# A change to a kernel

A Trainium2 kernel in raw Bass. Each change is traced through the code before it is run; then its result is given, and at the end why.

## The inputs

From the reference program:

~~~python
kernel_name = 'mk_lm_tower_d1_tok_ids768_r4_3e7bb3'
~~~

The reference program's inputs, by name, type and shape:

~~~text
x: int32 [64, 128]
fside_BSS_adj_cooc: float32 [64, 128, 128]
itok_BS_1_30519: int32 [64, 128]
fside_BSS_adj_het: float32 [64, 128, 128]
itok_BS_0_30521: int32 [64, 128]
fside_BSS_adj_isg: float32 [64, 128, 128]
itok_BS_1_30520: int32 [64, 128]
L0_tok_word_emb: float32 [30522, 192]
L0_tok_pos_emb: float32 [128, 192]
L0_tok_W_cooc: float32 [16, 192]
L0_tok_b_cooc: float32 [16]
L0_tok_W_het: float32 [16, 192]
L0_tok_b_het: float32 [16]
L0_tok_W_isg: float32 [16, 192]
L0_tok_b_isg: float32 [16]
L0_tok_W_proj: float32 [192, 240]
L0_tok_b_proj: float32 [192]
L0_tok_ln_gamma: float32 [192]
L0_tok_ln_beta: float32 [192]
L0_attn_w1: float32 [16, 3]
L0_attn_b1: float32 [16]
L0_attn_w2: float32 [16, 16]
L0_attn_b2: float32 [16]
L0_attn_w3: float32 [192, 16]
L0_attn_b3: float32 [192]
L0_attn_freq: float32 [16]
L0_attn_deltas_abs: float32 [192]
L0_attn_bias: float32 [192]
L0_ffn_Wr: float32 [8, 192]
L0_ffn_Wi: float32 [8, 768, 192]
L0_ffn_bi: float32 [8, 768]
L0_ffn_Wo: float32 [8, 192, 768]
L0_ffn_bo: float32 [8, 192]
~~~

## The kernel

This version passes the check below. Parts that the changes do not touch are left out, as marked.

~~~python
from contextlib import ExitStack
import concourse.bass as bass
from concourse import mybir
B, S, D = 64, 128, 192
V = 30522
GRAPHS, GD = 3, 16
E, F = 8, 768
D0 = 128
D1 = D - D0
PG = D1 + GRAPHS * GD
Q = 4
NQ = B // Q
# ... lines 13 to 18 left out
TS = 256
NT = (2 * B * S + E * (TS - 1)) // TS
NC = NT * TS // 128
CC = 8
# ... lines 23 to 28 stand in the diff
W3 = 3
WB = 2
# ... lines 31 to 37 left out
NFFT = 2 * S
EPS_TOK, EPS_LN = 1e-12, 1e-5
# ... lines 40 to 43 left out
MAGIC = 12582912.0
SPARE = TS
def tower(nc, t, out):
# ... lines 47 to 49 left out
    with ctx:
        def sb(name, shape, dt=fp32):
            return ctx.enter_context(nc.sbuf_tensor(name, shape, dt))
        def sem(name):
            return ctx.enter_context(nc.semaphore(name))
        def repeat(ap, at, n):
            dims = [list(d) for d in ap.ap]
            dims.insert(at, [0, n])
            return bass.AP(tensor=ap.tensor, offset=ap.offset, ap=dims)
# ... lines 59 to 63 left out
        def after(eng, semaphore, value):
            if not isinstance(value, int) or value > 0:
                eng.wait_ge(semaphore, value)
        def steps(eng, n, body, first=1, last=0):
            for it in range(first):
                body(it)
            with eng.Fori(first, n - last) as it:
                body(it)
            for it in range(n - last, n):
                body(it)
# ... lines 74 to 81 left out
        ident = sb("ident", [128, 128])
# ... lines 83 to 85 left out
        zero_f = sb("zero_f", [128, 2, D])
        iota_f = sb("iota_f", [128, 256])
# ... lines 88 to 95 stand in the diff
        posb = sb("posb", [128, D])
        scale_shift = sb("scale_shift", [128, 2 * D])
        gamma, beta = scale_shift[:, 0:D], scale_shift[:, D:2 * D]
        wg = sb("wg", [128, 2, GRAPHS, 128])
        gbias = sb("gbias", [128, 1])
# ... lines 101 to 103 left out
        filt = sb("filt", [128, 2, 4])
        net = sb("net", [16, 16 + D + 3 + 16 + S])
        w2T, w3T, net_cols = net[:, 0:16], net[:, 16:16 + D], net[:, 16 + D:19 + D]
        w1T, net_z = net[0:3, 19 + D:35 + D], net[0:3, 35 + D:35 + D + S]
        kT = sb("kT", [128, 2, NFFT])
        emb_g = sb("emb_g", [128, 2, Q, D])
        ev_g = sb("ev_g", [128, 2, GRAPHS, Q, D])
        adj_s = sb("adj_s", [128, 2, GRAPHS, Q, 128])
        gt_s = sb("gt_s", [128, 2, KG])
        xt0 = sb("xt0", [128, 2, Q * 128])
        xt1 = sb("xt1", [128, 2, Q * 128])
        ys = sb("ys", [128, 2, Q, D])
        start = ys[:, :, :, :].rearrange("p a b d -> p (a b d)")
        pos, bproj = start[:, 0:D], start[:, D:2 * D]
        posT0, posT1 = start[:, 2 * D:2 * D + 128], start[0:D1, 2 * D + 128:2 * D + 256]
        dec = start[:, 2 * D + 256:2 * D + 512].rearrange("p (c t) -> p c t", c=2)
        sinb = start[0:16, 2 * D + 512:2 * D + 1152].rearrange("p (n t) -> p n t", n=5)
# ... lines 121 to 133 stand in the diff
        xrow = U_room[:, 0:B * XROW // 2].bitcast(bf16).rearrange("p (b x) -> p b x", b=B)
        old_adj = adj_s[:, :, :, :, :].rearrange("p a j q h -> p (a j q h)")
# ... lines 136 to 191 left out
        bank = [ctx.enter_context(nc.psum_tensor(f"bank{i}", [128, 512], fp32)) for i in range(8)]
        loaded = sem("loaded")
        ids_in = sem("ids_in")
        cast_done = sem("cast_done")
        filt_step = sem("filt_step")
        filt_in = sem("filt_in")
        filt_arg = sem("filt_arg")
        kpad_stored = sem("kpad_stored")
        kready = sem("kready")
        dec_done = sem("dec_done")
        pos_done = sem("pos_done")
# ... lines 203 to 214 stand in the diff
        gt_ready = sem("gt_ready")
        gfeat = sem("gfeat")
        gfeat_ready = sem("gfeat_ready")
        proj = sem("proj")
        proj_read = sem("proj_read")
        ln_ready = sem("ln_ready")
        rows_done = sem("rows_done")
# ... lines 222 to 225 left out
        w_out = sem("w_out")
# ... lines 227 to 260 left out
        biased = sem("biased")
        yo_ready = sem("yo_ready")
# ... lines 263 to 268 stand in the diff
        @block.sync
        def _(sp):
            n = [0]
            def load(dst, src):
                n[0] += 1
                sp.dma_start(dst, src).then_inc(loaded, 16)
            sp.dma_start(ids_i[:, :, :], t["ids"].rearrange("p (j b) -> p j b", j=1 + GRAPHS)).then_inc(ids_in, 16)
# ... lines 276 to 295 left out
            def load_adj(i, p):
                for j in range(GRAPHS):
                    sp.dma_start(adj_s[:, p, j, :, :].rearrange("p r h -> p (r h)"),
                                 t["adj"][j][bass.ds(i * Q, Q), :, :].rearrange("b (c r) h -> (b c) (r h)", r=Q)).then_inc(adj_in[p], 16)
            def load_expert(e):
                sp.dma_start(wst[:, :], t["wsrc"][bass.ds(e, 1), :, :].rearrange("e p x -> p (e x)")).then_inc(w_in, 16)
                bi, bo = parts(blob)[2], parts(blob)[5]
# ... lines 303 to 318 stand in the diff
            sp.wait_ge(kpad_stored, 32)
# ... lines 320 to 326 stand in the diff
            with sp.Fori(1, NCH // RING) as it:
                for s in range(RING):
                    sp.wait_ge(turned, it * RING + s + 1 - RING)
                    load_toep(it * RING + s, s)
            def store_rows(g):
                sp.dma_start(out_rows[bass.ds(g * GRP, GRP), :, :].rearrange("b s d -> s b d"),
                             Hs[:, bass.ds(g * GRP, GRP), :]).then_inc(h_out, 16)
                sp.wait_ge(wts_done, g + 1)
                sp.sem_inc(sp_turn, 1)
                sp.wait_ge(lo_done, QG * (g + 1))
                sp.sem_inc(sp_turn, 1)
                sp.dma_start(xtab_d[bass.ds(g * (GRP * S), GRP * S), :].rearrange("(b s) x -> s b x", s=S),
                             xrow_f[:, bass.ds(g * GRP, GRP), :]).then_inc(xrow_out, 16)
            sp.wait_ge(cast_done, 1)
# ... lines 341 to 357 left out
            def reload(it):
                for w in range(WB):
# ... lines 360 to 367 left out
                    with sp.Else():
                        sp.sem_inc(wi_in[w], 16)
                    sp.wait_ge(biased, q - WB + 1)
                    sp.sem_inc(sp_turn, 1)
                    with sp.If(e != held):
                        load_down(e, w)
                    with sp.Else():
                        sp.sem_inc(wo_in[w], 16)
# ... lines 376 to 380 left out
                sp.wait_ge(scat[h], 16 * NT)
        @block.gpsimd
        def _(pool):
            def gathers(i):
                p = i % 2
                after(pool, emb_t, i - 1)
# ... lines 387 to 397 stand in the diff
            def low(i, p):
                pool.wait_ge(ln_done, i + 1)
                after(pool, xn_t, i - 1)
                pool.sem_inc(pool_turn, 1)
                nc.gpsimd.tensor_copy(xn1[:, p, :].rearrange("p (b d) -> p b d", b=Q), xn[:, p, :, D0:D]).then_inc(xn1_ready, 1)
# ... lines 403 to 405 left out
                nc.gpsimd.tensor_tensor(xrow[:, b, D + D1:2 * D], xn[:, p, :, 0:D0], xrow[:, b, 0:D0], ALU.subtract).then_inc(lo_done, 1)
# ... lines 407 to 415 left out
            def add_rows(q):
# ... lines 417 to 419 left out
                for h in range(2):
                    pool.indirect_dma_start(out, bass.IndirectOffsetOnAxis(ap=id_s[:, 2 * q + h:2 * q + h + 1], axis=0), yo[:, q % RX, h, :], None,
                                            compute_op=ALU.add).then_inc(scat[h], 16)
            pool.wait_ge(xrow_out, 16 * NG)
            pool.wait_ge(w_out, 16 * E)
# ... lines 425 to 433 left out
            for q in range(NT - 2, NT):
                add_rows(q)
# ... lines 436 to 480 stand in the diff
                for j in range(GRAPHS):
                    for c in range(2):
# ... lines 483 to 507 stand in the diff
                pe.wait_ge(turned, c + 1)
                for k in range(CC):
                    n = 2 if k < CC - 1 else 1
                    last = mm(bank[6 + s % 2][:, k * B:(k + n) * B], tp[:, s % 2, k, :],
                              Ut[:, bass.ds(c * CC + k, n), :].rearrange("p c b -> p (c b)"), start=True, stop=True)
# ... lines 513 to 598 left out
            def down_tile(q):
                it, w = q // WB, q % W3
                hi, lo = parts(wbuf[q % WB])[3:5]
# ... lines 602 to 604 left out
                for h in range(2):
                    ps = bank[5 + w][:, h * D:(h + 1) * D]
# ... lines 607 to 619 left out
                    down_tile(q - 1)
            down_tile(NT - 1)
# ... lines 622 to 687 stand in the diff
                for s in range(RING):
                    turn(it, s)
            def row_parts(i, p):
                after(act, xn_t, i - 1)
                after(act, lo_done, i - 1)
                for b in range(Q):
                    last = f(xn[:, p, b, :], Hs[:, bass.ds(i * Q + b, 1), :].rearrange("p b d -> p (b d)"), ACT.Identity,
                             scale=ln3[:, 0, bass.ds(i * Q + b, 1)], bias=ln3[:, 1, bass.ds(i * Q + b, 1)])
                last.then_inc(ln_done, 1)
                act.wait_ge(ln_done, i + 1)
                f(xrow[:, bass.ds(i * Q, Q), 0:D], xn[:, p, :, :], ACT.Copy).then_inc(hi_done, 1)
            def turned_parts(i, p):
# ... lines 700 to 702 left out
                f(xnT1[:, p, :], bank[2][:, 0:2 * 128], ACT.Copy).then_inc(xnT_ready, 1)
# ... lines 704 to 731 left out
            def hidden(q, w):
                bi = parts(wbuf[q % WB])[2]
                for c in range(0, FC, 2):
                    act.wait_ge(up, FC // 2 * q + c // 2 + 1)
                    for d in (c, c + 1):
                        ps = bank[2 + c // 2][:, (d % 2) * TS:(d % 2 + 1) * TS]
# ... lines 738 to 744 left out
        def _(dve):
            v = nc.vector
            fence = dve.drain
            dve.wait_ge(loaded, 16 * N_LOADS)
# ... lines 749 to 755 left out
            v.memset(mean_w[:, :], 0.0)
            for h in range(2):
# ... lines 758 to 764 stand in the diff
                for c, first in ((0, 0), (1, 128 - D1)):
                    v.memset(wg[first:128, c, j, 0:D1 + j * GD], 0.0)
# ... lines 767 to 776 stand in the diff
                v.tensor_scalar(sinb[:, 1, :], sinb[:, 1, :], MAGIC, None, ALU.subtract)
                src = sinb[:, 0, :]
                if n:
                    dve.wait_ge(filt_in, n)
                for c in (C1, C2, C3):
                    fence()
                    v.scalar_tensor_tensor(sinb[:, 2, :], sinb[:, 1, :], -c, src, ALU.mult, ALU.add)
# ... lines 784 to 803 stand in the diff
                fence()
                v.tensor_scalar(y.bitcast(i32), y.bitcast(i32), -1.0, float(0x5F3759DF), ALU.mult, ALU.add)
                for step in range(3):
                    fence()
                    v.tensor_tensor(t, y, y, ALU.mult)
                    fence()
                    v.tensor_tensor(t, t, x, ALU.mult)
                    fence()
                    v.scalar_tensor_tensor(out_ap if step == 2 else y, t, 1.5, y, ALU.add, ALU.mult)
                fence()
            def aggregate(n):
                fence()
# ... lines 816 to 857 stand in the diff
                dve.wait_ge(conv, c + 1)
                h = Hs[:, :, bass.ds(c * CC, CC)]
                v.tensor_tensor(h, h, bank[6 + s % 2][:, :].rearrange("p (c b) -> p b c", b=B), ALU.add).then_inc(conv_read, 1)
# ... lines 861 to 865 left out
            def row_stats(first, places):
                for b in places:
                    v.bn_stats(stats[:, b, :], Hs[:, bass.ds(first + b, 1), :].rearrange("p b d -> p (b d)"))
# ... lines 869 to 875 stand in the diff
                dve.wait_ge(logits, i + 1)
                lg = bank[3 + s][:, 0:Q * E].rearrange("p (b e) -> p b e", b=Q)
# ... lines 878 to 1010 left out
            def split_hidden(q, w, blocks):
                for c in blocks:
                    dve.wait_ge(gelu, FC // 2 * q + c // 2 + 1)
                    last = v.tensor_tensor(hl[w][:, c:c + 2, :], hf[w][:, c:c + 2, :], hh[w][:, c:c + 2, :], ALU.subtract)
# ... lines 1015 to 1048 left out
    cst = np.concatenate([np.eye(128, dtype=np.float32), (r[:, None] < r[None, :]).astype(np.float32),
                          np.tile(np.arange(256, dtype=np.float32), (128, 1)), np.tile(t[::-1], (128, 1)), r[:, None],
                          (B * S + r[:, None] + 128 * (np.arange(NC) % 2)[None, :]).astype(np.float32),
                          np.ldexp(np.float32(128) + r[:, None], np.concatenate([np.arange(TG) + B * k for k in range(2)])[None, :])
                          .astype(np.float32)], axis=1)
# ... lines 1054 to 1085 left out
~~~

## The check

Each version is built for the chip and then run in the instruction-level simulator with its race detector on. The run must end, and the outputs must be finite and agree with the reference within bounds. A version can fail by a data race, a semaphore race, a deadlock, NaN or inf, wrong values, a read of memory that it has not written, or a refusal by the build. The simulator fills memory that was never written with NaN and refuses most reads of bytes that still belong to an earlier tile.

## Change 1, to the kernel above

~~~diff
--- before.py
+++ after.py
@@ -23,6 +23,21 @@
 NCH = D // CC
 RING = 4
 KG = GRAPHS * Q
+NGQ = NQ // 2
+SETS = 4
+SB = 16
+SR = GRAPHS * SB
+ND = 2 * SR
+TV = 240
+TH = TV // 2
+VROWS = V - 127 * TV
+BU = 4
+NU = ND // BU
+HOTS = 3
+ET = 8
+NE = TV // ET
+EB = 3
+LN_GROUPS = (4, 4, 4, 2, 1, 1)
 QG = 4
 GRP = QG * Q
 NG = NQ // QG
@@ -88,8 +103,14 @@
         iota_r = sb("iota_r", [128, NC, 2], bf16)
         cst = sb("cst", [128, 128 + 128 + 256 + 128 + 1 + NC + 2 * TG])
         powers = cst[:, 641 + NC:641 + NC + 2 * TG].rearrange("p (k g) -> p k g", k=2)
-        mean_w = sb("mean_w", [128, Q])
-        cs = sb("cs", [128, 2, KG])
+        mean_w = sb("mean_w", [128, 2 * SR - Q])
+        csum = sb("csum", [SR, 2, 128])
+        c_set = sb("c_set", [128, SETS, SR])
+        hot_at = sb("hot_at", [128, 3, ND])
+        hot_hi = sb("hot_hi", [128, HOTS, BU, 128])
+        g_far = sb("g_far", [ND, D])
+        gt_far = sb("gt_far", [128, 2, ND])
+        f_far = sb("f_far", [128, 2 * SB])
         ids_i = sb("ids_i", [128, 1 + GRAPHS, B], i32)
         wp0 = sb("wp0", [128, D])
         wp1 = sb("wp1", [PG, D])
@@ -121,13 +142,18 @@
         stats = sb("stats", [128, GRP, 6])
         mv = sb("mv", [128, GRP, 2])
         rs = sb("rs", [128, 3, GRP])
-        ln1 = sb("ln1", [128, Q])
-        ln2 = sb("ln2", [128, 2, 2, Q])
+        mv2 = sb("mv2", [128, GRP, 2])
+        ln1 = sb("ln1", [128, 2, 2, Q])
+        ln2 = sb("ln2", [128, 2, B])
         ln3 = sb("ln3", [128, 2, B])
         Hs = sb("Hs", [128, B, D])
         U_room = sb("U", [128, max(D * B, B * XROW // 2)])
         U = U_room[:, 0:D * B]
         Ut = U.rearrange("p (c b) -> p c b", b=B)
+        C = U[:, 0:TH * ND].rearrange("p (t m) -> p t m", m=ND)
+        far = Hs[:, B // 2:B, :].rearrange("p b d -> p (b d)")
+        E_s = far[:, 0:EB * ET * D].rearrange("p (a t d) -> p a t d", a=EB, t=ET)
+        hot_lo = far[:, EB * ET * D:EB * ET * D + HOTS * BU * TH].rearrange("p (a m t) -> p a m t", a=HOTS, m=BU)
         wst = sb("wst", [128, WE])
         blob = sb("blob", [128, BLOB])
         xrow_f = U_room[:, 0:B * XROW // 2].rearrange("p (b x) -> p b x", b=B)
@@ -203,12 +229,27 @@
         pos_t = sem("pos_t")
         pos_ts = sem("pos_ts")
         adj_in = [sem(f"adj_in{p}") for p in range(2)]
+        summed = sem("summed")
+        adj_used = sem("adj_used")
+        cs_out = sem("cs_out")
+        cturn = sem("cturn")
+        c_ready = sem("c_ready")
+        hots = sem("hots")
+        built = sem("built")
+        evac = sem("evac")
+        e_in = [sem(f"e_in{k}") for k in range(EB)]
+        streamed = sem("streamed")
+        far_out = sem("far_out")
+        far_turn = sem("far_turn")
+        far_t = sem("far_t")
+        far_feat = sem("far_feat")
+        far_ready = sem("far_ready")
+        normed1 = sem("normed1")
+        ln1_ready = sem("ln1_ready")
         emb_in = [sem(f"emb_in{p}") for p in range(2)]
         ev_in = [sem(f"ev_in{p}") for p in range(2)]
         pool_turn = sem("pool_turn")
         sp_turn = sem("sp_turn")
-        colsum = sem("colsum")
-        cs_ready = sem("cs_ready")
         emb_t = sem("emb_t")
         xt_ready = sem("xt_ready")
         gvec = sem("gvec")
@@ -263,6 +304,12 @@
         scat = [sem(f"scat{h}") for h in range(2)]
         block = ctx.enter_context(nc.Block())
         N_LOADS = 16
+        def set_quad(n):
+            return (NGQ, 0, NGQ + 4, 4)[n // 4] + n % 4
+        def ln_group(i):
+            return next(g for g in range(len(LN_GROUPS)) if i < sum(LN_GROUPS[0:g + 1]))
+        def chunk_loads(s):
+            return sum(3 if r * ET < VROWS < (r + 1) * ET else 2 for r in range(s % EB, s + 1, EB))
         def store_expert(eng, e):
             eng.wait_ge(w_lo, e + 1)
             eng.dma_start(blob_d[bass.ds(e, 1), :, :].rearrange("e p x -> p (e x)"), blob[:, :]).then_inc(w_out, 16)
@@ -303,16 +350,32 @@
                 sp.dma_start(bi, t["bi"][bass.ds(e, 1), :, :].rearrange("e p x -> p (e x)")).then_inc(w_in, 16)
                 sp.dma_start(bo,
                               t["bo"][bass.ds(e, 1), :, :].rearrange("e o x -> o (e x)").to_broadcast([128, D])).then_inc(w_in, 16)
-            load_adj(0, 0)
-            load_adj(1, 1)
-            load_expert(0)
-            with sp.Fori(0, NQ // 2 - 1) as it:
-                for p in range(2):
-                    sp.wait_ge(colsum, 2 * it + p + 1)
-                    load_adj(2 * it + p + 2, p)
-                sp.wait_ge(w_out, 16 * (it + 1))
-                sp.sem_inc(sp_turn, 1)
-                load_expert(it + 1)
+            def load_chunk(s):
+                k, t0 = s % EB, s * ET
+                if s >= EB:
+                    sp.wait_ge(streamed, s - EB + 1)
+                full = 128 if t0 + ET <= VROWS else 127
+                for p0, p1 in ((0, 112), (112, full)):
+                    src = bass.AP(tensor=t["word_emb"].tensor, offset=(p0 * TV + t0) * D, ap=[[TV * D, p1 - p0], [1, ET * D]])
+                    sp.dma_start(E_s[p0:p1, k, :, :].rearrange("p t d -> p (t d)"), src).then_inc(e_in[k], 16)
+                if t0 < VROWS < t0 + ET:
+                    n = VROWS - t0
+                    src = bass.AP(tensor=t["word_emb"].tensor, offset=(127 * TV + t0) * D, ap=[[TV * D, 1], [1, n * D]])
+                    sp.dma_start(E_s[127:128, k, 0:n, :].rearrange("p t d -> p (t d)"), src).then_inc(e_in[k], 16)
+            def next_expert(e):
+                sp.wait_ge(w_out, 16 * e)
+                load_expert(e)
+            for n in range(NQ):
+                if n >= 2:
+                    sp.wait_ge(adj_used, n - 1)
+                load_adj(set_quad(n), n % 2)
+                if n == 7:
+                    load_expert(0)
+            for s in range(NE):
+                load_chunk(s)
+                if s in (2, 7, 12, 17, 21, 25):
+                    next_expert((2, 7, 12, 17, 21, 25).index(s) + 1)
+            next_expert(E - 1)
             sp.wait_ge(kready, 2)
             sp.dma_start(kpad_d[0:D0, :], kT[:, 0, :]).then_inc(kpad_stored, 16)
             sp.dma_start(kpad_d[D0:D, :], kT[0:D1, 1, :]).then_inc(kpad_stored, 16)
@@ -320,7 +383,7 @@
             def load_toep(c, s):
                 src = bass.AP(tensor=kpad_d.tensor, offset=c * (CC * NFFT), ap=[[1, 128], [NFFT, CC], [1, 128]])
                 sp.dma_start(toep[:, s, :, :], src).then_inc(toep_in[s], 16)
-            sp.wait_ge(gvec, NQ)
+            sp.wait_ge(gvec, NGQ)
             for s in range(RING):
                 load_toep(s, s)
             store_expert(sp, E - 1)
@@ -387,11 +450,16 @@
                 for b in range(Q):
                     pool.indirect_dma_start(emb_g[:, p, b, :], None, t["word_emb"],
                                             bass.IndirectOffsetOnAxis(ap=ids_i[:, 0, i * Q + b:i * Q + b + 1], axis=0)).then_inc(emb_in[p], 16)
-                after(pool, gvec, i - 1)
-                for j in range(GRAPHS):
-                    for b in range(Q):
-                        pool.indirect_dma_start(ev_g[:, p, j, b, :], None, t["word_emb"],
-                                                bass.IndirectOffsetOnAxis(ap=ids_i[:, 1 + j, i * Q + b:i * Q + b + 1], axis=0)).then_inc(ev_in[p], 16)
+                if i < NGQ:
+                    after(pool, gvec, i - 1)
+                    for j in range(GRAPHS):
+                        if j == 1:
+                            pool.wait_ge(emb_in[p], 16 * Q * (i // 2 + 1))
+                        if j == 2:
+                            pool.wait_ge(ev_in[p], 16 * (KG * (i // 2) + Q))
+                        for b in range(Q):
+                            pool.indirect_dma_start(ev_g[:, p, j, b, :], None, t["word_emb"],
+                                                    bass.IndirectOffsetOnAxis(ap=ids_i[:, 1 + j, i * Q + b:i * Q + b + 1], axis=0)).then_inc(ev_in[p], 16)
             pool.wait_ge(ids_in, 16)
             for i in range(NQ):
                 gathers(i)
@@ -436,45 +504,53 @@
         @block.tensor
         def _(pe):
             mm = nc.tensor.matmul
-            pe.wait_ge(loaded, 16 * N_LOADS)
-            mm(bank[0][0:16, 0:128], w1T, net_z, start=True, stop=True).then_inc(filt_step, 1)
-            nc.tensor.transpose(bank[1][:, 0:128], pos[:, 0:D0], cst[:, 0:128])
-            nc.tensor.transpose(bank[1][0:D1, 128:256], pos[:, D0:D], cst[:, 0:128]).then_inc(pos_t, 1)
-            pe.wait_ge(pos_ts, 1)
-            mm(bank[2][:, 0:D], posT0[:, :], wp0[:, :], start=True, stop=False)
-            mm(bank[2][:, 0:D], posT1[:, :], wp1[0:D1, :], start=False, stop=True).then_inc(pos_t, 1)
-            pe.wait_ge(filt_in, 1)
-            mm(bank[0][0:16, 128:256], w2T, sinb[:, 3, :], start=True, stop=True).then_inc(filt_step, 1)
-            pe.wait_ge(filt_in, 2)
-            mm(bank[0][:, 256:384], w3T[:, 0:D0], sinb[:, 4, :], start=True, stop=True)
-            mm(bank[0][0:D1, 384:512], w3T[:, D0:D], sinb[:, 4, :], start=True, stop=True).then_inc(filt_step, 1)
-            pe.wait_ge(kready, 2)
-            pe.wait_ge(pos_done, 1)
-            pe.wait_ge(cast_done, 1)
-            def column_means(n, i, p):
-                pe.wait_ge(adj_in[p], 16 * GRAPHS * n)
-                after(pe, cs_ready, i)
-                for j in range(GRAPHS):
-                    k = p * KG + j * Q
-                    for r in range(Q):
-                        last = mm(bank[0][:, k:k + Q], adj_s[:, p, j, r, :], mean_w[:, :], start=r == 0, stop=r == Q - 1)
-                last.then_inc(colsum, 1)
-            def turn_embeddings(it, i, p):
+            def column_sums(k):
+                after(pe, c_ready, k - 1)
+                for n in range(4 * k, 4 * k + 4):
+                    pe.wait_ge(summed, n + 1)
+                    for j in range(GRAPHS):
+                        first = SR - Q - (j * SB + Q * (n % 4))
+                        last = mm(bank[4 + k % 2][0:SR, 0:128], mean_w[:, first:first + SR], adj_s[:, n % 2, j, 0, :],
+                                  start=n % 4 == 0 and j == 0, stop=n % 4 == 3 and j == GRAPHS - 1)
+                    last.then_inc(adj_used, 1)
+            def turn_sums(k):
+                pe.wait_ge(cs_out, k + 1)
+                mm(bank[4 + k % 2][:, 0:SR], csum[:, k % 2, :], ident[0:SR, 0:SR], start=True, stop=True).then_inc(cturn, 1)
+            def build(u):
+                pe.wait_ge(hots, u + 1)
+                after(pe, evac, u - 1)
+                for i in range(BU):
+                    last = mm(bank[6 * (u % 2)][:, i * TH:(i + 1) * TH], hot_hi[:, u % HOTS, i, :], hot_lo[:, u % HOTS, i, :], start=True, stop=True)
+                last.then_inc(built, 1)
+            def stream(s):
+                if s % (NE // 2) == 0:
+                    pe.wait_ge(evac, NU * (2 * s // NE + 1))
+                pe.wait_ge(e_in[s % EB], 16 * chunk_loads(s))
+                for tt in range(ET):
+                    at_t = s * ET + tt
+                    rows = 128 if at_t < VROWS else 127
+                    last = mm(bank[7][0:ND, 0:D], C[0:rows, at_t % TH, :], E_s[0:rows, s % EB, tt, :], start=at_t == 0, stop=at_t == TV - 1)
+                last.then_inc(streamed, 1)
+            def turn_embeddings(i):
+                p = i % 2
                 after(pe, xt_ready, i)
-                pe.wait_ge(emb_in[p], 16 * Q * (it + 1))
+                pe.wait_ge(emb_in[p], 16 * Q * (i // 2 + 1))
                 for b in range(Q):
                     nc.tensor.transpose(bank[1][:, b * 128:(b + 1) * 128], emb_g[:, p, b, 0:D0], ident[:, :])
                     last = nc.tensor.transpose(bank[2][0:D1, b * 128:(b + 1) * 128], emb_g[:, p, b, D0:D], ident[:, :])
                 last.then_inc(emb_t, 1)
-            def graph_vectors(it, i, p):
-                pe.wait_ge(cs_ready, i + 1)
+            def graph_vectors(i):
+                p = i % 2
+                pe.wait_ge(c_ready, 2 if i < 4 else 4)
                 after(pe, gfeat_ready, i)
-                pe.wait_ge(ev_in[p], 16 * KG * (it + 1))
+                pe.wait_ge(ev_in[p], 16 * KG * (i // 2 + 1))
                 for j in range(GRAPHS):
                     for b in range(Q):
                         k = j * Q + b
-                        mm(bank[3][:, k:k + 1], ev_g[:, p, j, b, 0:D0], cs[:, p, k:k + 1], start=True, stop=True)
-                        last = mm(bank[3][:, 16 + k:17 + k], ev_g[:, p, j, b, D - 128:D], cs[:, p, k:k + 1], start=True, stop=True)
+                        c = j * SB + Q * (i % 4) + b
+                        here = c_set[:, 1 if i < 4 else 3, c:c + 1]
+                        mm(bank[3][:, k:k + 1], ev_g[:, p, j, b, 0:D0], here, start=True, stop=True)
+                        last = mm(bank[3][:, 16 + k:17 + k], ev_g[:, p, j, b, D - 128:D], here, start=True, stop=True)
                 last.then_inc(gvec, 1)
             def graph_features(i):
                 pe.wait_ge(gt_ready, i + 1)
@@ -483,25 +559,112 @@
                         last = mm(bank[3][:, 256:256 + Q], wg[:, c, j, :], gt_s[:, c, j * Q:(j + 1) * Q],
                                   start=j == 0 and c == 0, stop=j == GRAPHS - 1 and c == 1)
                 last.then_inc(gfeat, 1)
-            def project(i, p):
-                after(pe, proj_read, i - 1)
+            def project(i):
+                p = i % 2
+                after(pe, proj_read, i)
+                pe.wait_ge(xt_ready, i + 1)
                 pe.wait_ge(gfeat_ready, i + 1)
                 for b in range(Q):
-                    ps = bank[4 + 2 * p + b // 2][:, (b % 2) * D:(b % 2 + 1) * D]
+                    ps = bank[4 + b // 2][:, (b % 2) * D:(b % 2 + 1) * D]
                     mm(ps, xt0[:, p, b * 128:(b + 1) * 128], wp0[:, :], start=True, stop=False)
                     last = mm(ps, xt1[0:PG, p, b * 128:(b + 1) * 128], wp1[:, :], start=False, stop=True)
                 last.then_inc(proj, 1)
-            def pair(it):
-                for p in range(2):
-                    i = 2 * it + p
-                    turn_embeddings(it, i, p)
-                    if not (isinstance(i, int) and i == NQ - 1):
-                        column_means(it + 1 + p, i + 1, 1 - p)
-                    graph_vectors(it, i, p)
-                    graph_features(i)
-                    project(i, p)
-            column_means(1, 0, 0)
-            steps(pe, NQ // 2, pair, last=1)
+            def enter(i):
+                turn_embeddings(i)
+                graph_vectors(i)
+            def far_rows():
+                pe.wait_ge(far_out, 1)
+                for c, first in ((0, 0), (1, D - 128)):
+                    last = nc.tensor.transpose(bank[6][:, c * ND:(c + 1) * ND], g_far[:, first:first + 128], ident[0:ND, 0:ND])
+                last.then_inc(far_turn, 1)
+            def far_features():
+                pe.wait_ge(far_t, 1)
+                for k in range(2):
+                    for j in range(GRAPHS):
+                        for c in range(2):
+                            m = k * SR + j * SB
+                            last = mm(bank[0][:, k * SB:(k + 1) * SB], wg[:, c, j, :], gt_far[:, c, m:m + SB],
+                                      start=j == 0 and c == 0, stop=j == GRAPHS - 1 and c == 1)
+                last.then_inc(far_feat, 1)
+            pe.wait_ge(loaded, 16 * N_LOADS)
+            mm(bank[7][0:16, 0:128], w1T, net_z, start=True, stop=True).then_inc(filt_step, 1)
+            nc.tensor.transpose(bank[1][:, 0:128], pos[:, 0:D0], cst[:, 0:128])
+            nc.tensor.transpose(bank[1][0:D1, 128:256], pos[:, D0:D], cst[:, 0:128]).then_inc(pos_t, 1)
+            pe.wait_ge(cast_done, 1)
+            column_sums(0)
+            pe.wait_ge(pos_ts, 1)
+            mm(bank[2][:, 0:D], posT0[:, :], wp0[:, :], start=True, stop=False)
+            mm(bank[2][:, 0:D], posT1[:, :], wp1[0:D1, :], start=False, stop=True).then_inc(pos_t, 1)
+            column_sums(1)
+            turn_sums(0)
+            turn_sums(1)
+            pe.wait_ge(filt_in, 1)
+            mm(bank[7][0:16, 128:256], w2T, sinb[:, 3, :], start=True, stop=True).then_inc(filt_step, 1)
+            for u in range(0, 3):
+                build(u)
+            column_sums(2)
+            column_sums(3)
+            build(3)
+            build(4)
+            turn_sums(2)
+            turn_sums(3)
+            pe.wait_ge(filt_in, 2)
+            mm(bank[7][:, 256:384], w3T[:, 0:D0], sinb[:, 4, :], start=True, stop=True)
+            mm(bank[7][0:D1, 384:512], w3T[:, D0:D], sinb[:, 4, :], start=True, stop=True).then_inc(filt_step, 1)
+            build(5)
+            pe.wait_ge(pos_done, 1)
+            enter(0)
+            for u in range(6, 9):
+                build(u)
+            graph_features(0)
+            for u in range(9, 12):
+                build(u)
+            project(0)
+            for u in range(12, 18):
+                build(u)
+            enter(1)
+            for u in range(18, 21):
+                build(u)
+            graph_features(1)
+            for u in range(21, 24):
+                build(u)
+            project(1)
+            pe.wait_ge(kready, 2)
+            for s in range(NE // 2):
+                stream(s)
+                if s in (3, 9):
+                    enter(2 + s // 6)
+                if s in (5, 11):
+                    graph_features(2 + s // 6)
+                if s in (7, 13):
+                    project(2 + s // 6)
+            for u in range(NU, 2 * NU):
+                build(u)
+                if u == 29:
+                    enter(4)
+                if u == 32:
+                    graph_features(4)
+                if u == 35:
+                    project(4)
+            for s in range(NE // 2, NE):
+                stream(s)
+                if s == 18:
+                    enter(5)
+                if s == 20:
+                    graph_features(5)
+                if s == 22:
+                    project(5)
+            enter(6)
+            far_rows()
+            graph_features(6)
+            far_features()
+            project(6)
+            enter(7)
+            graph_features(7)
+            for i in range(NGQ, NQ):
+                turn_embeddings(i)
+                project(i - 1)
+            project(NQ - 1)
             pe.wait_ge(rows_done, NQ)
             def chunk(it, s):
                 c = it * RING + s
@@ -622,66 +785,155 @@
         @block.scalar
         def _(act):
             f = nc.scalar.activation
-            act.wait_ge(pos_t, 1)
-            f(posT0[:, :], bank[1][:, 0:128], ACT.Copy)
-            f(posT1[:, :], bank[1][0:D1, 128:256], ACT.Copy).then_inc(pos_ts, 1)
-            for n in range(2):
-                act.wait_ge(filt_arg, n + 1)
-                f(sinb[:, 3 + n, :], sinb[:, 2, :], ACT.Sin).then_inc(filt_in, 1)
-            act.wait_ge(cast_done, 1)
-            act.wait_ge(loaded, 16 * N_LOADS)
-            trow = cst[:, 512:640]
-            f(dec[:, 0, :], trow, ACT.Exp, scale=filt[:, 0, 3:4])
-            f(dec[0:D1, 1, :], trow[0:D1, :], ACT.Exp, scale=filt[0:D1, 1, 3:4]).then_inc(dec_done, 1)
-            def column_copy(i, p):
-                act.wait_ge(colsum, i + 1)
-                after(act, gvec, i - 1)
-                f(cs[:, p, :], bank[0][:, p * KG:(p + 1) * KG], ACT.Copy).then_inc(cs_ready, 1)
-            def embedding_copy(i, p):
+            def sums_out(k):
+                act.wait_ge(adj_used, 4 * (k + 1))
+                after(act, cturn, k - 1)
+                f(csum[:, k % 2, :], bank[4 + k % 2][0:SR, 0:128], ACT.Copy).then_inc(cs_out, 1)
+            def sums_in(k):
+                act.wait_ge(cturn, k + 1)
+                f(c_set[:, k, :], bank[4 + k % 2][:, 0:SR], ACT.Copy).then_inc(c_ready, 1)
+            def evacuate(u):
+                act.wait_ge(built, u + 1)
+                if u == NU:
+                    act.wait_ge(streamed, NE // 2)
+                m = (u % NU) * BU
+                f(C[:, :, m:m + BU], bank[6 * (u % 2)][:, 0:BU * TH].rearrange("p (m t) -> p t m", m=BU), ACT.Copy).then_inc(evac, 1)
+            def embedding_copy(i):
+                p = i % 2
                 act.wait_ge(emb_t, i + 1)
                 after(act, proj, i - 1)
                 f(xt0[:, p, :], bank[1][:, :], ACT.Copy)
                 f(xt1[0:D1, p, :], bank[2][0:D1, :], ACT.Copy).then_inc(xt_ready, 1)
-            def graphs(i, p):
+            def vector_copy(i):
                 act.wait_ge(gvec, i + 1)
                 f(gt_s[:, 0, :], bank[3][:, 0:KG], ACT.Copy)
                 f(gt_s[:, 1, :], bank[3][:, 16:16 + KG], ACT.Copy).then_inc(gt_ready, 1)
+            def enter(i):
+                embedding_copy(i)
+                vector_copy(i)
+            def features(i):
                 act.wait_ge(gfeat, i + 1)
-                f(xt1[D1:PG, p, :].rearrange("p (b s) -> p b s", b=Q), repeat(bank[3][D1:PG, 256:256 + Q], 2, 128), ACT.Relu,
+                f(xt1[D1:PG, i % 2, :].rearrange("p (b s) -> p b s", b=Q), repeat(bank[3][D1:PG, 256:256 + Q], 2, 128), ACT.Relu,
                   bias=gbias[D1:PG, :]).then_inc(gfeat_ready, 1)
-            def normal(i, p):
-                act.wait_ge(ln_ready, i + 1)
+            def far_copy(i):
+                b = (i - NGQ) * Q
+                f(xt1[D1:PG, i % 2, :].rearrange("p (b s) -> p b s", b=Q), repeat(f_far[D1:PG, b:b + Q], 2, 128), ACT.Copy).then_inc(gfeat_ready, 1)
+            def first_norm(i):
+                p = i % 2
+                act.wait_ge(ln1_ready, i + 1)
                 for b in range(Q):
-                    last = f(Ut[:, :, bass.ds(i * Q + b, 1)].rearrange("p c b -> p (c b)"),
-                             Hs[:, bass.ds(i * Q + b, 1), :].rearrange("p b d -> p (b d)"), ACT.Identity,
-                             scale=ln2[:, p, 0, b:b + 1], bias=ln2[:, p, 1, b:b + 1])
+                    last = f(ys[:, p, b, :], ys[:, p, b, :], ACT.Identity, scale=ln1[:, p, 0, b:b + 1], bias=ln1[:, p, 1, b:b + 1])
+                last.then_inc(normed1, 1)
+            def normal(i):
+                act.wait_ge(ln_ready, ln_group(i) + 1)
+                for b in range(Q * i, Q * (i + 1)):
+                    last = f(Ut[:, :, b:b + 1].rearrange("p c b -> p (c b)"), Hs[:, b:b + 1, :].rearrange("p b d -> p (b d)"), ACT.Identity,
+                             scale=ln2[:, 0, b:b + 1], bias=ln2[:, 1, b:b + 1])
                 last.then_inc(rows_done, 1)
             def split_hi(e):
                 act.wait_ge(w_in, 48 * (e + 1))
                 f(parts(blob)[0], wst[:, 0:WI], ACT.Copy)
                 f(parts(blob)[3], wst[:, WI:WE], ACT.Copy).then_inc(w_hi, 1)
-            def pairs(it):
-                for p in range(2):
-                    i = 2 * it + p
-                    embedding_copy(i, p)
-                    if not (isinstance(i, int) and i == NQ - 1):
-                        column_copy(i + 1, 1 - p)
-                    graphs(i, p)
-                    if p:
-                        split_hi(it)
-                    if not (isinstance(i, int) and i == 0):
-                        normal(i - 1, 1 - p)
-                if not (isinstance(it, int) and it > 0):
-                    store_expert(act, it)
-            column_copy(0, 0)
-            steps(act, NQ // 2, pairs, last=1)
+            act.wait_ge(pos_t, 1)
+            f(posT0[:, :], bank[1][:, 0:128], ACT.Copy)
+            f(posT1[:, :], bank[1][0:D1, 128:256], ACT.Copy).then_inc(pos_ts, 1)
+            act.wait_ge(filt_arg, 1)
+            f(sinb[:, 3, :], sinb[:, 2, :], ACT.Sin).then_inc(filt_in, 1)
+            sums_out(0)
+            sums_out(1)
+            sums_in(0)
+            sums_in(1)
+            act.wait_ge(filt_arg, 2)
+            f(sinb[:, 4, :], sinb[:, 2, :], ACT.Sin).then_inc(filt_in, 1)
+            trow = cst[:, 512:640]
+            f(dec[:, 0, :], trow, ACT.Exp, scale=filt[:, 0, 3:4])
+            f(dec[0:D1, 1, :], trow[0:D1, :], ACT.Exp, scale=filt[0:D1, 1, 3:4]).then_inc(dec_done, 1)
+            for u in range(0, 3):
+                evacuate(u)
+            sums_out(2)
+            sums_out(3)
+            evacuate(3)
+            evacuate(4)
+            sums_in(2)
+            sums_in(3)
+            evacuate(5)
+            enter(0)
+            for u in range(6, 9):
+                evacuate(u)
+            features(0)
+            for u in range(9, 15):
+                evacuate(u)
+            split_hi(0)
+            first_norm(0)
+            for u in range(15, 18):
+                evacuate(u)
+            enter(1)
+            for u in range(18, 21):
+                evacuate(u)
+            features(1)
+            for u in range(21, 24):
+                evacuate(u)
+            store_expert(act, 0)
+            first_norm(1)
+            for i in (2, 3):
+                enter(i)
+                split_hi(i - 1)
+                features(i)
+                store_expert(act, i - 1)
+                first_norm(i)
+            split_hi(3)
+            for u in range(NU, 30):
+                evacuate(u)
+            store_expert(act, 3)
+            enter(4)
+            for u in range(30, 33):
+                evacuate(u)
+            features(4)
+            for u in range(33, 39):
+                evacuate(u)
+            first_norm(4)
+            for u in range(39, 2 * NU):
+                evacuate(u)
+            split_hi(4)
+            enter(5)
+            store_expert(act, 4)
+            features(5)
+            split_hi(5)
+            first_norm(5)
+            store_expert(act, 5)
+            split_hi(6)
+            act.wait_ge(streamed, NE)
+            f(g_far[:, :], bank[7][0:ND, 0:D], ACT.Copy).then_inc(far_out, 1)
+            enter(6)
+            act.wait_ge(far_turn, 1)
+            f(gt_far[:, :, :], bank[6][:, 0:2 * ND].rearrange("p (c m) -> p c m", c=2), ACT.Copy).then_inc(far_t, 1)
+            features(6)
+            act.wait_ge(far_feat, 1)
+            f(f_far[D1:PG, :], bank[0][D1:PG, 0:2 * SB], ACT.Relu, bias=gbias[D1:PG, :]).then_inc(far_ready, 1)
+            enter(7)
+            first_norm(6)
+            features(7)
+            store_expert(act, 6)
+            normal(0)
+            act.wait_ge(far_ready, 1)
+            for i in range(NGQ, NQ):
+                embedding_copy(i)
+                far_copy(i)
+                first_norm(i - 1)
+                for n in {8: (1, 2), 9: (3,), 10: (4,), 11: (5, 6), 12: (7,), 14: (8, 9), 15: (10,)}.get(i, ()):
+                    normal(n)
+                if i == 13:
+                    split_hi(7)
+            first_norm(NQ - 1)
+            for n in range(11, NQ - 1):
+                normal(n)
             def turn(it, s):
                 act.wait_ge(toep_in[s], 16 * (it + 1))
                 after(act, conv, it * RING + s - 1)
                 f(tp[:, s % 2, :, :], reverse(toep[:, s, :, :]), ACT.Copy).then_inc(turned, 1)
             turn(0, 0)
             turn(0, 1)
-            normal(NQ - 1, 1)
+            normal(NQ - 1)
             for s in range(2, RING):
                 turn(0, s)
             with act.Fori(1, NCH // RING) as it:
@@ -758,7 +1010,7 @@
                 v.memset(wr1[h * D1:(h + 1) * D1, (1 - h) * E:(2 - h) * E], 0.0)
             fence()
             for b in range(Q):
-                v.memset(mean_w[b * 128 // Q:(b + 1) * 128 // Q, b:b + 1], 1.0 / 128)
+                v.memset(mean_w[b * 128 // Q:(b + 1) * 128 // Q, SR - Q + b:SR - Q + b + 1], 1.0 / 128)
             v.memset(kT[:, :, S:NFFT], 0.0)
             v.memset(wg[0:128 - D1, 1, :, :], 0.0)
             for j in range(GRAPHS):
@@ -767,10 +1019,10 @@
                     v.memset(wg[first:128, c, j, D1 + (j + 1) * GD:128], 0.0)
             v.tensor_scalar(filt[:, 0, 3:4], filt[:, 0, 0:1], -1.0, None, ALU.mult)
             v.tensor_scalar(filt[0:D1, 1, 3:4], filt[0:D1, 1, 0:1], -1.0, None, ALU.mult).then_inc(cast_done, 1)
-            for n in range(2):
+            def filter_argument(n):
                 dve.wait_ge(filt_step, n + 1)
                 fence()
-                v.tensor_scalar(sinb[:, 0, :], bank[0][0:16, n * 128:(n + 1) * 128], net_cols[:, n:n + 1], net_cols[:, 2:3], ALU.add, ALU.mult)
+                v.tensor_scalar(sinb[:, 0, :], bank[7][0:16, n * 128:(n + 1) * 128], net_cols[:, n:n + 1], net_cols[:, 2:3], ALU.add, ALU.mult)
                 fence()
                 v.tensor_scalar(sinb[:, 1, :], sinb[:, 0, :], 1.0 / TWO_PI, MAGIC, ALU.mult, ALU.add)
                 fence()
@@ -784,20 +1036,55 @@
                     src = sinb[:, 2, :]
                 fence()
                 v.tensor_scalar(sinb[:, 2, :], sinb[:, 2, :], 3.1415925, -3.1415925, ALU.min, ALU.max).then_inc(filt_arg, 1)
-            dve.wait_ge(filt_step, 3)
-            dve.wait_ge(dec_done, 1)
-            for c, n in ((0, D0), (1, D1)):
-                kk = kT[0:n, c, 0:S]
-                v.tensor_scalar(kk, bank[0][0:n, 256 + 128 * c:384 + 128 * c], filt[0:n, c, 1:2], 1.0 / NFFT, ALU.add, ALU.mult)
-                fence()
-                v.tensor_tensor(kk, kk, dec[0:n, c, :], ALU.mult)
-                fence()
-                v.tensor_tensor(kT[0:n, c, S - 1:S], kT[0:n, c, S - 1:S], filt[0:n, c, 2:3], ALU.add).then_inc(kready, 1)
-            dve.wait_ge(pos_t, 2)
-            v.tensor_tensor(posb[:, :], bank[2][:, 0:D], bproj[:, :], ALU.add).then_inc(pos_done, 1)
-            def rsqrt(n, out_ap, eps):
+            def filter_taps():
+                dve.wait_ge(filt_step, 3)
+                dve.wait_ge(dec_done, 1)
+                parts_k = ((kT[0:D0, 0, 0:S], 0, D0), (kT[0:D1, 1, 0:S], 1, D1))
+                for kk, c, n in parts_k:
+                    v.tensor_scalar(kk, bank[7][0:n, 256 + 128 * c:384 + 128 * c], filt[0:n, c, 1:2], 1.0 / NFFT, ALU.add, ALU.mult)
+                fence()
+                for kk, c, n in parts_k:
+                    v.tensor_tensor(kk, kk, dec[0:n, c, :], ALU.mult)
+                fence()
+                for kk, c, n in parts_k:
+                    v.tensor_tensor(kT[0:n, c, S - 1:S], kT[0:n, c, S - 1:S], filt[0:n, c, 2:3], ALU.add).then_inc(kready, 1)
+            def position_bias():
+                dve.wait_ge(pos_t, 2)
+                v.tensor_tensor(posb[:, :], bank[2][:, 0:D], bproj[:, :], ALU.add).then_inc(pos_done, 1)
+            def far_places():
+                dve.wait_ge(ids_in, 16)
+                vf, hi, lo = (hot_at[:, n, :] for n in range(3))
+                for k in range(2):
+                    v.tensor_copy(vf[:, k * SR:(k + 1) * SR].rearrange("p (j b) -> p j b", j=GRAPHS),
+                                  ids_i[:, 1:1 + GRAPHS, (2 + k) * SB:(3 + k) * SB])
+                fence()
+                v.tensor_scalar(hi, vf, 0.5, 1.0 / TV, ALU.add, ALU.mult)
+                fence()
+                v.tensor_scalar(hi, hi, -0.5, MAGIC, ALU.add, ALU.add)
+                fence()
+                v.tensor_scalar(hi, hi, MAGIC, None, ALU.subtract)
+                fence()
+                v.scalar_tensor_tensor(lo, hi, -float(TV), vf, ALU.mult, ALU.add)
+                fence()
+            def row_sums(k):
+                for n in range(4 * k, 4 * k + 4):
+                    dve.wait_ge(adj_in[n % 2], 16 * GRAPHS * (n // 2 + 1))
+                    a = adj_s[:, n % 2, :, :, :]
+                    v.tensor_tensor(a[:, :, 0:2, :], a[:, :, 0:2, :], a[:, :, 2:4, :], ALU.add)
+                    fence()
+                    v.tensor_tensor(a[:, :, 0, :], a[:, :, 0, :], a[:, :, 1, :], ALU.add).then_inc(summed, 1)
+            def one_hots(u):
+                h, m0, slot_u = u // NU, (u % NU) * BU, u % HOTS
+                after(dve, built, u - HOTS + 1)
+                v.tensor_tensor(hot_lo[:, slot_u, :, :], repeat(iota_f[:, h * TH:(h + 1) * TH], 1, BU), repeat(hot_at[:, 2, m0:m0 + BU], 2, TH), ALU.is_equal)
+                for i in range(BU):
+                    m = m0 + i
+                    c = c_set[:, 2 * (m // SR), m % SR:m % SR + 1]
+                    last = v.tensor_scalar(hot_hi[:, slot_u, i, :], iota_f[:, 0:128], hot_at[:, 1, m:m + 1], c, ALU.is_equal, ALU.mult)
+                last.then_inc(hots, 1)
+            def rsqrt(n, out_ap, var, eps):
                 y, t, x = rs[:, 0, 0:n], rs[:, 1, 0:n], rs[:, 2, 0:n]
-                v.tensor_scalar(x, mv[:, 0:n, 1], eps, None, ALU.add)
+                v.tensor_scalar(x, var, eps, None, ALU.add)
                 fence()
                 v.tensor_scalar(y.bitcast(i32), x.bitcast(i32), 1, None, ALU.logical_shift_right)
                 v.tensor_scalar(x, x, -0.5, None, ALU.mult)
@@ -816,42 +1103,98 @@
                 for b in range(n):
                     v.bn_aggr(mv[:, b, :], stats[:, b, :])
                 fence()
-            def moments(n, src):
-                for b in range(n):
-                    v.bn_stats(stats[:, b, :], src(b))
-                aggregate(n)
-            def rows(i, p):
+            def first_moments(i):
+                p = i % 2
                 dve.wait_ge(proj, i + 1)
                 for h in range(Q // 2):
-                    last = v.tensor_tensor(ys[:, p, 2 * h:2 * h + 2, :], bank[4 + 2 * p + h][:, 0:2 * D].rearrange("p (b d) -> p b d", b=2),
+                    last = v.tensor_tensor(ys[:, p, 2 * h:2 * h + 2, :], bank[4 + h][:, 0:2 * D].rearrange("p (b d) -> p b d", b=2),
                                            repeat(posb[:, :], 1, 2), ALU.add)
                 last.then_inc(proj_read, 1)
                 fence()
-                moments(Q, lambda b: ys[:, p, b, :])
-                rsqrt(Q, ln1[:, :], EPS_TOK)
-                h = lambda b: Hs[:, bass.ds(i * Q + b, 1), :].rearrange("p b d -> p (b d)")
                 for b in range(Q):
-                    v.scalar_tensor_tensor(ys[:, p, b, :], ys[:, p, b, :], mv[:, b, 0:1], gamma[:, :], ALU.subtract, ALU.mult)
+                    v.bn_stats(stats[:, b, :], ys[:, p, b, :])
+                aggregate(Q)
+                rsqrt(Q, ln1[:, p, 0, :], mv[:, 0:Q, 1], EPS_TOK)
+                v.scalar_tensor_tensor(ln1[:, p, 1, :], mv[:, 0:Q, 0], -1.0, ln1[:, p, 0, :], ALU.mult, ALU.mult).then_inc(ln1_ready, 1)
+            def hidden_rows(i):
+                p, g = i % 2, ln_group(i)
+                at_i = (i - sum(LN_GROUPS[0:g])) * Q
+                dve.wait_ge(normed1, i + 1)
+                h = Hs[:, i * Q:(i + 1) * Q, :]
+                v.tensor_tensor(ys[:, p, :, :], ys[:, p, :, :], repeat(gamma[:, :], 1, Q), ALU.mult)
+                fence()
+                v.tensor_tensor(h, ys[:, p, :, :], repeat(beta[:, :], 1, Q), ALU.add)
                 fence()
                 for b in range(Q):
-                    v.scalar_tensor_tensor(h(b), ys[:, p, b, :], ln1[:, b:b + 1], beta[:, :], ALU.mult, ALU.add)
-                fence()
-                moments(Q, h)
-                after(dve, rows_done, i - 1)
-                rsqrt(Q, ln2[:, p, 0, :], EPS_LN)
-                v.scalar_tensor_tensor(ln2[:, p, 1, :], mv[:, 0:Q, 0], -1.0, ln2[:, p, 0, :], ALU.mult, ALU.mult).then_inc(ln_ready, 1)
-                fence()
+                    v.bn_stats(stats[:, Q + b, :], h[:, b, :])
+                fence()
+                for b in range(Q):
+                    v.bn_aggr(mv2[:, at_i + b, :], stats[:, Q + b, :])
+                fence()
+                n = LN_GROUPS[g] * Q
+                if at_i + Q == n:
+                    b = slice((i + 1) * Q - n, (i + 1) * Q)
+                    rsqrt(n, ln2[:, 0, b], mv2[:, 0:n, 1], EPS_LN)
+                    v.scalar_tensor_tensor(ln2[:, 1, b], mv2[:, 0:n, 0], -1.0, ln2[:, 0, b], ALU.mult, ALU.mult).then_inc(ln_ready, 1)
+                    fence()
             def split_lo(e):
                 dve.wait_ge(w_hi, e + 1)
                 hi_up, lo_up, _, hi_down, lo_down, _ = parts(blob)
                 v.tensor_tensor(lo_up, wst[:, 0:WI], hi_up, ALU.subtract)
                 v.tensor_tensor(lo_down, wst[:, WI:WE], hi_down, ALU.subtract).then_inc(w_lo, 1)
-            def pairs(it):
-                rows(2 * it, 0)
-                if not (isinstance(it, int) and it > 0):
-                    split_lo(it)
-                rows(2 * it + 1, 1)
-            steps(dve, NQ // 2, pairs, last=1)
+            filter_argument(0)
+            far_places()
+            row_sums(0)
+            row_sums(1)
+            filter_argument(1)
+            dve.wait_ge(c_ready, 1)
+            for u in range(0, 3):
+                one_hots(u)
+            row_sums(2)
+            row_sums(3)
+            position_bias()
+            for u in range(3, 6):
+                one_hots(u)
+            filter_taps()
+            for u in range(6, 12):
+                one_hots(u)
+            dve.wait_ge(c_ready, 3)
+            for u in range(12, 15):
+                one_hots(u)
+            first_moments(0)
+            split_lo(0)
+            for u in range(15, 21):
+                one_hots(u)
+            hidden_rows(0)
+            for u in range(21, 24):
+                one_hots(u)
+            first_moments(1)
+            for u in range(24, 27):
+                one_hots(u)
+            hidden_rows(1)
+            for i in (2, 3):
+                split_lo(i - 1)
+                first_moments(i)
+                hidden_rows(i)
+            split_lo(3)
+            for u in range(27, 39):
+                one_hots(u)
+            first_moments(4)
+            for u in range(39, 45):
+                one_hots(u)
+            hidden_rows(4)
+            for u in range(45, 48):
+                one_hots(u)
+            split_lo(4)
+            first_moments(5)
+            split_lo(5)
+            hidden_rows(5)
+            split_lo(6)
+            first_moments(6)
+            for i in range(7, NQ):
+                first_moments(i)
+                hidden_rows(i - 1)
+            hidden_rows(NQ - 1)
             split_lo(E - 1)
             def add_conv(it, s):
                 c = it * RING + s
@@ -869,7 +1212,7 @@
             def scales(first, n):
                 aggregate(n)
                 at_g = bass.ds(first, n)
-                rsqrt(n, ln3[:, 0, at_g], EPS_LN)
+                rsqrt(n, ln3[:, 0, at_g], mv[:, 0:n, 1], EPS_LN)
                 v.scalar_tensor_tensor(ln3[:, 1, at_g], mv[:, 0:n, 0], -1.0, ln3[:, 0, at_g], ALU.mult, ALU.mult).then_inc(moments_done, 1)
                 fence()
             def choices(i, s):
~~~

### Trace

1. Hunks in order.
- Constants: NGQ=8, SETS=4, SB=16, SR=48, ND=96, TV=240, TH=120, VROWS=30522-30480=42, BU=4, NU=24, HOTS=3, NE=30, EB=3, LN_GROUPS.
- Buffers: wider `mean_w`; new `csum`, `c_set`, `hot_at`, `hot_hi`, `g_far`, `gt_far`, `f_far`, `mv2`. `C` lies in U. `E_s` and `hot_lo` lie in the upper half of Hs.
- Semaphores: new ones; `colsum` and `cs_ready` are removed.
- SP: adjacency order, vocabulary chunks, interleaved expert loads; the toep wait becomes `gvec` 8.
- Pool: event gathers only for i<8, with two new waits inside.
- PE: column sums in banks 4/5, builds in 0/6, stream in 7, filter in 7, projection in 4/5.
- ACT and DVE: unrolled schedules, `first_norm`, grouped second norm, `rsqrt` with a `var` argument.

2. Aliases. `C` takes 120*96=11520 of 12288 floats. `E_s` takes 4608 and `hot_lo` 1440, so 6048 of 32*192=6144. Does a hidden row overwrite a live chunk? `hidden_rows(8)` is the first write at batch 32 and follows `first_moments(9)`, which waits `proj` 10; PE issues that after stream(29). `normal(0)` writes Ut over `C` after `act.wait_ge(streamed, NE)`. Both regions are free by then. The added buffers are about 12 KB; the total cannot be formed.

3. Column sums. The ones sit at columns 44+b. The window starts at 44-(16j+4(n%4)), from 44 down to 0, so output row 16j+4(n%4)+b gets the sum and the last window ends at 92. Bank 4 is reused by `column_sums(2)` after `c_ready` 1, and bank 5 by k=3 after 2. `csum` slot 0 is rewritten after `cturn` 1. `load_adj` for n=2 waits `adj_used` 1, and n=15 waits 14. The in-place DVE sums have a fence between them and `summed` after them.

4. Set order. `set_quad` gives quads 8-11, 0-3, 12-15, 4-7. Far m uses set 0 or 2 through `2 * (m // SR)`; near quads use 1 or 3. DVE waits `c_ready` 1 before u=0 and 3 before u=12, where m reaches 48. The indices agree.

5. One-hot arithmetic. For v=30521, (v+0.5)/240-0.5 is about 126.673, which rounds to 127; lo=41. The margin of 0.5/240 is well above fp32 error near 127. The iota slice ends at 240 of 256. Slot u%3 is rewritten after `built` reaches u-2. Bank 6*(u%2) is rewritten after `evac` reaches u-1. 480 columns fit a bank.

6. Chunks. For s=0..4 all 128 partitions are full. s=5 covers t=40..47: two loads for 127 partitions and a third for two rows of partition 127; `chunk_loads` counts three. PE takes 128 rows for at_t<42 and 127 after, so no unwritten row is read. Slot reuse waits `streamed` s-2, and each slot has its own semaphore.

7. Removed ACT waits. Does `Exp` now read `filt` before `cast_done`? It follows `filt_arg` 2, whose DVE producer comes after the filt writes and several drains. `cst` is covered because `pos_t` follows `loaded` on PE. The order survives.

8. Filter and start area. Bank 7 is first streamed after `kready` 2. `first_moments(0)` writes ys after `position_bias` and `filter_taps`, and the latter waited `filt_step` 3 and `dec_done`. Bank 2 is reused after `pos_done`.

9. Deadlock, first part. DVE `filter_argument(1)` needs PE `turn_sums(1)`, which needs ACT `sums_out(1)`, which follows `filt_arg` 1: available. Builds 0-5 match the evacuations around `sums_out(2)` and `sums_in(3)`. Build 14 needs one_hots(14), issued before `first_moments(0)`; ACT `split_hi(0)` follows evacuate(14) and frees DVE's `split_lo(0)`. No cycle.

10. Deadlock, middle and end. SP stops after chunk 7 for `w_out` 32; ACT needs graph features 2 from PE after stream 5, already loadable. After chunk 17 it needs `w_out` 64; ACT reaches it after evacuate(29), which needs builds 24-29 only. DVE's one_hots 27-38 need `built` up to 36, reachable since `enter(4)` and `features(4)` alternate the same way on both engines. After chunk 25 it needs store 5, behind `project(5)` at s=22. Expert 7 is loaded after store 6 and split at i=13. All move.

11. Normalisation. ys slot 1 is rewritten by `first_moments(7)` after `hidden_rows(5)`. `ln1` is double-buffered and `hidden_rows(i-2)` has waited `normed1`. The groups sum to 16. ACT normal(4) at i=10 needs `hidden_rows(7)`, which follows `first_moments(8)`; normal(8) at i=14 needs `hidden_rows(11)`. `mv2` is fenced before reuse.

12. Far features. `g_far` is read from bank 7 after `streamed` 30; bank 6 was evacuated by u=47 and bank 0 by u=46. The transposed slices begin at 0 and 64, as the near vectors do. `f_far` column (i-8)*4 matches batch i*4.

13. Pool waits. At j==1, `pool.wait_ge(emb_in[p], 16 * Q * (i // 2 + 1))` asks 64 at i=0, the total of everything issued on it: exact. At j==2 the line is `pool.wait_ge(ev_in[p], 16 * (KG * (i // 2) + Q))`, asking 64 at i=0. Which increments are pending? Four gathers of j=0 and four of j=1 are issued, all `.then_inc(ev_in[p], 16)`, so 128 can arrive. Does anything complete j=0 before j=1 starts? The wait between them is on `emb_in`, which says nothing about ev gathers. So the 64 can be made of mixed increments.

14. Does queue order close it? The Trainium skill's DMA page says two DMAs in flight that share a semaphore can fill each other's count, and that DMAs through one queue are not ordered in completion. At i=2 the wait is 16*16=256 on a base of 192, again with 128 pending. The same holds for every near quad. No data depends on this wait: PE waits the full 192*(i//2+1), and slot reuse waits `gvec`. The values therefore stay right; only the wait itself is ambiguous.

15. Other shared waits. `w_in` asks 48 per expert with one expert in flight; `adj_in` and `e_in` ask full totals per slot; `w_out` is serial. The wait in step 13 is the only printed partial one on a semaphore with more increments pending.

16. Weighing. Data flow, banks, values and progress hold. The one fault is the partial `ev_in` wait, met at the first quad, where increments of j=0 and j=1 can both satisfy it. The remaining doubt is whether the detector treats Pool's gathers as ordered in completion. The forecast is a semaphore race at that wait, with a pass as the main alternative.

Verdict before the run: it fails with a semaphore race (chance of passing: 50 in 100).

### Result

The version failed with a semaphore race.

~~~text
SemaphoreRace: Pool (I-625) waits for semaphore $135 ev_in0 >= 64, which can be met by Pool (I-600) (incremented it to 16), Pool (I-603) (incremented it to 32), Pool (I-606) (incremented it to 48), Pool (I-609) (incremented it to 64) and also by Pool (I-613) (incremented it to 80), Pool (I-616) (incremented it to 96), Pool (I-619) (incremented it to 112), Pool (I-622) (incremented it to 128): on hardware the wait may pass after either.
~~~

## Trying a fix

Steps 13 and 14 found it: I-625's `ev_in0 >= 64` is the `j == 2` wait, met by j=0 (I-600 to I-609) or by j=1 (I-613 to I-622). A repair must count all eight issued gathers, `2 * Q`. No other printed wait shares the slip.

~~~diff
--- before.py
+++ after.py
@@ -457,5 +457,5 @@
                             pool.wait_ge(emb_in[p], 16 * Q * (i // 2 + 1))
                         if j == 2:
-                            pool.wait_ge(ev_in[p], 16 * (KG * (i // 2) + Q))
+                            pool.wait_ge(ev_in[p], 16 * (KG * (i // 2) + 2 * Q))
                         for b in range(Q):
                             pool.indirect_dma_start(ev_g[:, p, j, b, :], None, t["word_emb"],
~~~

At i=0 the wait asks 128, at i=2 it asks 320: each time the total of every increment issued on that semaphore. The j=2 gathers come after the wait, so none can stand in. Gathers finish without further help, so no deadlock arises, and the throttle only tightens. No buffer or total grows. The doubt left is a later fault that the early stop hid, perhaps in an alias on left-out lines such as `toep`. Chance of passing: 86 in 100.

The patched version deadlocked.

~~~text
DeadlockException: Deadlock detected!
simulate(): machine quiescent with 11 timeline(s) still parked — deadlock:
  Core 0: PE waits for DVE, DVE waits for PE.
  The program has branches, so an instruction said to be still to come may never run.
  Core 0: PE is stuck at I-2788 (EventSemaphore, just before kernel.py:569): proj_read (Sem146) is 2 and must be >= 3. DVE I-12718 (TensorTensor, kernel.py:1110) would add 1, but comes 1 instruction after I-12717, where DVE is stuck; 13 more instructions would add to it.
  Core 0: DVE is stuck at I-12717 (TensorTensor, kernel.py:1110): proj (Sem145) is 2 and must be >= 3. PE I-2796 (Matmult, kernel.py:570) would add 1, but comes 8 instructions after I-2788, where PE is stuck; 13 more instructions would add to it.
[cut]
~~~

### A second try, on top of the first

The run gets past the `ev_in` race, so the first try cured that fault; a second one that it hid now shows. PE I-2788 waits `proj_read` >= 3 while `proj` is 2, and DVE I-12717 waits `proj` >= 3. `project(i)` waits `proj_read` for i, so PE is in `project(3)` and `project(2)` never ran. In the first stream loop `project(2 + s // 6)` runs at s of 7 and 13; 7 // 6 is 1 and 13 // 6 is 2, giving quads 3 and 4. The change's index is at fault, and step 10 missed it. The same index gives 2 and 3 for `enter` at 3 and 9 and `graph_features` at 5 and 11, so those stand. A repair must project quads 2 and 3 there; `s // 8` gives 0 and 1. The message is cut at its end.

~~~diff
--- before.py
+++ after.py
@@ -638,5 +638,5 @@
                     graph_features(2 + s // 6)
                 if s in (7, 13):
-                    project(2 + s // 6)
+                    project(2 + s // 8)
             for u in range(NU, 2 * NU):
                 build(u)
~~~

`project(2)` then waits `proj_read` 2, which `first_moments(1)` supplies, and raises `proj` to 3 for `first_moments(2)`; `project(3)` follows after stream 13. Quads 0 to 15 are each projected once, in order, and expert stores 1 to 3 come due where SP waits. A recount of the later schedules on PE, ACT, DVE and SP finds no cycle. The risk is a race or an alias on left-out lines in the part not yet run. Chance of passing: 82 in 100.

The patched version passed the check.

The last run confirms that the patched version passes the check (not run on a chip). Its index cures the deadlock by calling `project(2)` and `project(3)`. The first patch cures the race with more order than the change asked: j=2 now waits for j=1 as well as j=0, giving up the overlap of j=1 with j=2 that the change asked for. So the first try's "must count all eight" is too strong: a semaphore of its own for each `j` would also remove the ambiguity. Its "no deadlock arises" holds for that wait alone. No run tested the index without the wait. The doubts of both tries about aliases on left-out lines were guesses; the fault that the early stop hid lay in a printed line.

## Why change 1 failed

A wait for a count must not be reachable through increments that it does not mean, unless they are ordered after the wait or after those that it counts. The message reports a wait that breaks this rule; the DMA page of the Trainium skill supports it. Before the change no wait split the event gathers: PE waited for the full total, and `gvec` held back the next use of the slot.

On a chip the wait could pass early, but no data rests on it in the failing code. PE waits for the full `16 * KG * (i // 2 + 1)`, and slot reuse waits on `gvec`. By the printed code only the checker objects (not run on a chip); an early pass only loosens the pacing of gathers.

The second fault has its own rule: an unrolled schedule has to call each stage once for each quad that the stage handles, in the order in which its semaphore counts are waited for. Before the change `pair` did so by taking one `i = 2 * it + p` for all its stages.

The trace in hindsight. The forecast was right, and by the true cause. Steps 13 and 14 decided it: 64 asked with 128 pending, and no completion order on the queue.

Statements in steps 3, 10 and 16 are false.
- Step 3, "the last window ends at 92": the first window, starting at 44, ends at 92; the last starts at 0 and ends at 48.
- Step 10, "needs builds 24-29 only": `evacuate` at `u == NU` also has `act.wait_ge(streamed, NE // 2)`, which is 15, and `store_expert` waits for `w_lo`. Chunks 0 to 14 are loaded before that stop, and the patched version passed with both waits in it, so by themselves they close no cycle.
- Step 10, "ACT reaches it", "reachable" and "All move", and step 16, "progress" holds and "The one fault": `project(2)` is never called, and the second run deadlocked there. That fault is separate from the race, which stopped the first run earlier. The patched version mends both.

The result settles step 16's doubt: the detector does not take Pool's gathers as ordered in completion.

To carry over. When a wait for part of the DMAs on a semaphore is added, count every increment on it that is not ordered after the wait. If the target is below that total, later DMAs can satisfy the wait in place of the intended ones, even on one queue, unless they are ordered after the intended ones, as when they were issued only after a wait that covered those. When a loop is unrolled by hand, work out each computed index at every value it is used with.
